# A change to a kernel

A Trainium2 kernel in raw Bass. Each change is traced through the code before it is run; then its result is given, and at the end why.

## The inputs

From the reference program:

~~~python
kernel_name = 'mk_macaron_d1_jaxref_r8_ccf4f0'
~~~

The reference program's inputs, by name, type and shape:

~~~text
L0_attn_y: float32 [1, 2048, 128]
L0_attn_Wq: float32 [1024, 128]
L0_attn_bq: float32 [1024]
L0_attn_Wk: float32 [1024, 128]
L0_attn_bk: float32 [1024]
L0_attn_Wv: float32 [1024, 128]
L0_attn_bv: float32 [1024]
L0_attn_Wo: float32 [128, 1024]
L0_attn_bo: float32 [128]
L0_ffn_w_gate: float32 [352, 128]
L0_ffn_w_up: float32 [352, 128]
L0_ffn_w_down: float32 [128, 352]
~~~

## The kernel

This version passes the check below. Parts that the changes do not touch are left out, as marked.

~~~python
from contextlib import ExitStack
import math
import concourse.bass as bass
from concourse import mybir
F32, F16, BF16, I32 = mybir.dt.float32, mybir.dt.float16, mybir.dt.bfloat16, mybir.dt.int32
ALU, ACT, AX = mybir.AluOpType, mybir.ActivationFunctionType, mybir.AxisListType
P = 128
N, D = 2048, 128
H, DK = 16, 64
E = H * DK
FF = 352
QB = 16
T = N // P
PAIRS = H // 2
FC = 3
FREM = FF - 2 * P
WS = 256.0
VW = 2 * DK + 1
QW = 512
# ... lines 20 to 25 left out
RING = 4
KB4 = N // QW
MXH = T * KB4
OFF = 8
PRE = 2 * OFF
LNP = math.log(256.0)
# ... lines 32 to 38 stand in the diff
        def sb(name, shape, dt):
            return ctx.enter_context(nc.sbuf_tensor(name, shape, dt))
        def sem(name):
            return ctx.enter_context(nc.semaphore(name))
# ... lines 43 to 45 left out
        k_hi, k_lo = dram("k_hi", [E, N], F16), dram("k_lo", [E, N], F16)
        v_all = dram("v_all", [P, T, H, VW], F16)
        x = sb("x", [P, T, D], F32)
# ... lines 49 to 57 stand in the diff
        ln_s = sb("ln_s", [P, 6, T], F32)
        amax = sb("amax", [P, T * D // QB], F32)
        qscale = sb("qscale", [P, T * D // QB], F32)
        qinv = sb("qinv", [P, T * D // QB], F32)
# ... lines 62 to 67 stand in the diff
        top = {}
        def phase(name):
            top[name] = 0
            def take(n, dt=F32):
                words = n if dt == F32 else (n + 1) // 2
                a = top[name]
                top[name] += (words + 7) // 8 * 8
                assert top[name] <= ARENA, (name, top[name] * 4)
# ... lines 76 to 86 stand in the diff
        ht = A(2 * FC * P)
# ... lines 88 to 137 stand in the diff
        down_done, res_done = sem("down_done"), sem("res_done")
        xnt_done, xhi_done, xlo_done = sem("xnt_done"), sem("xhi_done"), sem("xlo_done")
        wsplit = sem("wsplit")
        ones_set = sem("ones_set")
# ... lines 142 to 148 stand in the diff
        v_in = [sem("v_in0"), sem("v_in1")]
        m_in = [sem("m_in0"), sem("m_in1")]
        mrow_in = [sem("mrow_in0"), sem("mrow_in1")]
        scores, exps, split_v, split_p, pv = sem("scores"), sem("exps"), sem("split_v"), sem("split_p"), sem("pv")
        ring_full, ring_free = sem("ring_full"), sem("ring_free")
        mneg_ready = sem("mneg_ready")
        ocopy, post = sem("ocopy"), sem("post")
        o_turned, ot_ready, oproj, yt_ready, y_turned, y_added = (
            sem("o_turned"), sem("ot_ready"), sem("oproj"), sem("yt_ready"), sem("y_turned"), sem("y_added"))
        out_sem = sem("out_sem")
        block = ctx.enter_context(nc.Block())
# ... lines 160 to 165 stand in the diff
            at = 2 * (j + OFF)
            par = 1 if at < MXH else (0 if at < 2 * MXH else 1)
            return [(par, (at + i) % MXH) for i in range(2)]
        TURN = (HS - OFF, PS - OFF)
        RING0 = MXH + 1 + PRE
        RINGP = 2 * MXH + 2
        @block.sync
        def _(sp):
            sp.dma_start(x[:, :, :], x_rows).then_inc(x_in, 16)
            for c in range(2):
                sp.dma_start(tiles(wraw[:, 0:3 * P], FC)[:, c, :], w_gate[c * P:(c + 1) * P, :]).then_inc(w_in, 16)
                sp.dma_start(tiles(wraw[:, 3 * P:6 * P], FC)[:, c, :], w_up[c * P:(c + 1) * P, :]).then_inc(w_in, 16)
# ... lines 178 to 210 stand in the diff
                sp.dma_start(mq[DK:P, a, :], q_lo[r, :]).then_inc(m_in[a], 16)
                sp.dma_start(mk[0:DK, a, :], k_hi[r, :]).then_inc(m_in[a], 16)
                sp.dma_start(mk[DK:P, a, :], k_hi[r, :]).then_inc(m_in[a], 16)
            def load_set(row, a):
                r = bass.ds(row, DK)
                sp.dma_start(ka[0:DK, a, :], k_hi[r, :]).then_inc(set_in[a], 16)
                sp.dma_start(ka[DK:P, a, :], k_hi[r, :]).then_inc(set_in[a], 16)
                sp.dma_start(qa[0:DK, a, :], q_hi[r, :]).then_inc(set_in[a], 16)
                sp.dma_start(qa[DK:P, a, :], q_lo[r, :]).then_inc(set_in[a], 16)
                sp.dma_start(kb[0:DK, a, :], k_lo[r, :]).then_inc(set_in[a], 16)
                sp.dma_start(qb[0:DK, a, :], q_hi[r, :]).then_inc(set_in[a], 16)
            def load_v(n, a):
                sp.dma_start(vs[:, a, :, :], v_all[:, :, bass.ds(n, 1), :].rearrange("p t o c -> p t (o c)")
                             ).then_inc(v_in[a], 16)
# ... lines 225 to 257 stand in the diff
                sp.dma_start(out_rows[:, bass.ds(2 * i, 2), :], x[:, bass.ds(2 * i, 2), :]).then_inc(out_sem, 16)
# ... lines 259 to 265 stand in the diff
            nc.gpsimd.memset(ident[:, :], 0.0).then_inc(ident_ready, 1)
            pool.wait_ge(ident_ready, 1)
            nc.gpsimd.affine_select(out=ident[:, :], in_=ident[:, :], compare_op=ALU.not_equal, fill=1.0, base=0,
# ... lines 269 to 274 stand in the diff
                nc.gpsimd.tensor_tensor(pl[:, r, 0:PQ], pf[:, r, 0:PQ], pf[:, r, 0:PQ].bitcast(BF16)[:, 1::2],
                                        ALU.subtract).then_inc(split_p, 1)
            for s in range(LEAD):
                split(s, 0)
            with pool.Fori(0, PAIRS - 1, 1) as p:
                for j in range(PS):
# ... lines 281 to 286 stand in the diff
                act.wait_ge(sqrt_in, k + 1)
                nc.scalar.activation(ln_s[:, 1, :], ln_s[:, 0, :], ACT.Sqrt).then_inc(sqrt_out, 1)
# ... lines 289 to 301 stand in the diff
                nc.scalar.activation(h4[0:FREM, :, 2 * P:3 * P], ps[0:FREM, 5:7, 2 * P:3 * P],
                                     ACT.Copy).then_inc(ht_ready, 1)
            def ffn(k):
                copy_x(PAIRS * k)
                silu(PAIRS * k)
                with act.Fori(0, PAIRS - 1, 1) as i:
                    copy_x(PAIRS * k + i + 1)
                    silu(PAIRS * k + i + 1)
                    copy_h(PAIRS * k + i)
# ... lines 311 to 318 stand in the diff
            square_root(1)
            for c in range(4):
                act.wait_ge(xnt_done, c + 1)
# ... lines 322 to 330 stand in the diff
                    if s == 0:
                        act.wait_ge(qf_done, CREDIT + 2 * i + 1)
                        act.wait_ge(qk_out[0], DMA_CREDIT + 32 * i)
# ... lines 334 to 344 stand in the diff
                if s >= RING:
                    act.wait_ge(pv, CREDIT + g - RING + 1)
                elif not (isinstance(p, int) and p == 0):
                    act.wait_ge(pv, CREDIT + PS * p + s - RING + 1)
                nc.scalar.activation(pf[:, s % RING, :].rearrange("p (b c) -> p b c", b=2),
                                     ps[:, 2 * (s % 2):2 * (s % 2) + 2, :], ACT.Exp, scale=DK ** -0.5,
                                     bias=lnp_col[:, 0:1]).then_inc(exps, 1)
# ... lines 352 to 372 left out
            with act.Fori(0, 4, 1) as b:
                for c in range(PAIRS):
                    act.wait_ge(o_turned, PAIRS * b + c + 1)
                    if c >= 2:
                        act.wait_ge(oproj, CREDIT + PAIRS * b + c - 1)
                    else:
                        act.wait_ge(oproj, CREDIT + PAIRS * b)
# ... lines 380 to 386 stand in the diff
        def _(dve):
            done = [0]
            def link(ins):
                done[0] += 1
                ins.then_inc(straight, 1)
                dve.wait_ge(straight, done[0])
# ... lines 393 to 395 left out
            def norm(k, dst):
                for t in range(T):
                    loose(nc.vector.bn_stats(stats[:, t, :], x[:, t, :]))
                dve.wait_ge(straight, done[0])
                for t in range(T):
                    loose(nc.vector.bn_aggr(mv[:, t, :], stats[:, t, :]))
                dve.wait_ge(straight, done[0])
                var, root, inv, quo, both, rstd = (ln_s[:, i, :] for i in range(6))
                nc.vector.tensor_scalar(var, mv[:, :, 1], EPS, None, ALU.add).then_inc(sqrt_in, 1)
                dve.wait_ge(sqrt_out, k + 1)
                link(nc.vector.reciprocal(inv, root))
                link(nc.vector.tensor_tensor(quo, var, inv, ALU.mult))
                link(nc.vector.tensor_tensor(both, quo, root, ALU.add))
                link(nc.vector.tensor_scalar(both, both, 0.5, None, ALU.mult))
                link(nc.vector.reciprocal(rstd, both))
                for t in range(T):
                    loose(nc.vector.tensor_scalar(dst[:, t * D:(t + 1) * D], x[:, t, :], mv[:, t, 0:1],
                                                  rstd[:, t:t + 1], ALU.subtract, ALU.mult))
                dve.wait_ge(straight, done[0])
            def quantise(chain, src, codes, m, inv, scale, am, n):
                blocks = lambda a: a[:, 0:n].rearrange("p (b c) -> p b c", c=QB)
                nb = n // QB
                wide = lambda a: a[:, 0:nb].unsqueeze(2).broadcast_to([P, nb, QB])
# ... lines 419 to 425 left out
                chain(nc.vector.tensor_scalar(m[:, 0:n], m[:, 0:n], 1.0, MAGIC, ALU.max, ALU.mult))
                chain(nc.vector.tensor_tensor(codes[:, 0:n], codes[:, 0:n], m[:, 0:n], ALU.add))
# ... lines 428 to 459 stand in the diff
                nc.vector.scalar_tensor_tensor(out=xx, in0=tiles(ps[:, 7, 0:2 * D], 2), scalar=0.5, in1=xx,
                                               op0=ALU.mult, op1=ALU.add).then_inc(res_done, 1)
# ... lines 462 to 483 stand in the diff
            nb = WALL // QB
            nc.vector.tensor_tensor(wdq.rearrange("p (b c) -> p b c", c=QB),
# ... lines 486 to 491 stand in the diff
            norm(1, xn_b)
# ... lines 493 to 502 stand in the diff
                                        xt_hi[:, c * QW:(c + 1) * QW], ALU.subtract).then_inc(xlo_done, 1)
            with dve.Fori(0, PAIRS, 1) as i:
                for s in range(2):
                    dve.wait_ge(qk_out[s], DMA_CREDIT + 32 * i)
                    if s == 1:
                        dve.wait_ge(qf_done, CREDIT + 2 * i + 2)
# ... lines 509 to 545 stand in the diff
                nc.vector.tensor_copy(mrow[:, par, :], ps[0:T, 6 + ring_slot(ring, p), 0:P]).then_inc(ring_free, 1)
            def split(s, p):
                r = s % RING
                dve.wait_ge(exps, PS * p + s + 1)
                nc.vector.tensor_tensor(pl[:, r, PQ:2 * QW], pf[:, r, PQ:2 * QW],
                                        pf[:, r, PQ:2 * QW].bitcast(BF16)[:, 1::2],
                                        ALU.subtract).then_inc(split_v, 1)
            def normalise(u, p):
# ... lines 554 to 566 left out
                chain(nc.vector.tensor_tensor(n3, o3, rs.unsqueeze(2).broadcast_to([P, 4, DK]), ALU.mult))
                b, a = u % UNITS, u // UNITS
                cols = bass.ds(P * p + DK * a, DK)
# ... lines 570 to 577 stand in the diff
            for s in range(VLEAD):
                split(s, 0)
            def pair(p, last):
                ring = 0
# ... lines 582 to 600 left out
            with dve.Fori(0, 4, 1) as b:
                dve.wait_ge(y_turned, CREDIT + b + 1)
                xx = x[:, bass.ds(4 * b, 4), :]
                nc.vector.tensor_tensor(xx, tiles(ps[:, 3, :], 4), xx, ALU.add).then_inc(y_added, 1)
            dve.wait_ge(y_added, CREDIT + 4)
            ffn(1)
        @block.tensor
        def _(pe):
            pe.wait_ge(ident_ready, 3)
# ... lines 610 to 615 left out
            for c in range(FC):
                r = P if c < 2 else FREM
# ... lines 618 to 639 stand in the diff
                        r = P if c < 2 else FREM
                        last = nc.tensor.transpose(ps[0:r, 5 + t, c * P:(c + 1) * P],
                                                   hs_[:, t * FF + c * P:t * FF + c * P + r], ident[:, :])
                last.then_inc(h_turned, 1)
            def down(g):
                pe.wait_ge(ht_ready, CREDIT + 2 * (g + 1))
                pe.wait_ge(res_done, CREDIT + g)
                for t in range(2):
                    for c in range(FC):
                        r = P if c < 2 else FREM
                        last = nc.tensor.matmul(ps[:, 7, t * D:(t + 1) * D],
                                                ht[0:r, (t * FC + c) * P:(t * FC + c + 1) * P], wd_t[0:r, c, :],
                                                start=(c == 0), stop=(c == FC - 1))
# ... lines 653 to 668 stand in the diff
            for c in range(4):
                for t in range(4):
                    last = nc.tensor.transpose(ps[:, c, t * P:(t + 1) * P],
# ... lines 672 to 681 stand in the diff
                        o = ps[:, 4 * s + b, :]
                        nc.tensor.matmul(o, w_hi[:, w], xt_hi[:, tok], start=True, stop=False)
                        nc.tensor.matmul(o, w_hi[:, w], xt_lo[:, tok], start=False, stop=False)
# ... lines 685 to 693 stand in the diff
                        w = slice(2 * E + c * QW, 2 * E + (c + 1) * QW)
                        nc.tensor.matmul(o, xt_hi[:, tok], w_hi[:, w], start=True, stop=False)
# ... lines 696 to 715 stand in the diff
                g = PS * p + s
# ... lines 717 to 731 left out
            def weigh(j, i, p):
# ... lines 733 to 741 left out
                for q in range(4):
                    cols = slice(i * QW + q * P, i * QW + (q + 1) * P)
# ... lines 744 to 748 left out
                    last = nc.tensor.matmul(o[:, DK:VW], pl[:, r, cols], vt[:, DK:VW], start=False,
# ... lines 750 to 758 stand in the diff
                max_block(1, m, MXH + 1 + m, None)
# ... lines 760 to 762 left out
            def pair(p, last):
                ring = 0
# ... lines 765 to 786 left out
            with pe.Fori(0, 4, 1) as b:
# ... lines 788 to 807 left out
                for t in range(4):
                    last = nc.tensor.transpose(ps[:, 3, t * P:(t + 1) * P], yt[:, t * P:(t + 1) * P], ident[:, :])
# ... lines 810 to 812 left out
def kernel(L0_attn_y, L0_attn_Wq, L0_attn_bq, L0_attn_Wk, L0_attn_bk, L0_attn_Wv, L0_attn_bv, L0_attn_Wo,
# ... lines 814 to 817 left out
    lay = np.ascontiguousarray
    arrays = {
# ... lines 820 to 826 stand in the diff
    args = [nc.dram_tensor(f"in_{n}", arrays[n].shape, mybir.dt.from_np(arrays[n].dtype), kind="ExternalInput").ap()
# ... lines 828 to 832 left out
~~~

## The check

Each version is built for the chip and then run in the instruction-level simulator with its race detector on. The run must end, and the outputs must be finite and agree with the reference within bounds. A version can fail by a data race, a semaphore race, a deadlock, NaN or inf, wrong values, a read of memory that it has not written, or a refusal by the build. The simulator fills memory that was never written with NaN and refuses most reads of bytes that still belong to an earlier tile.

## Change 1, to the kernel above

~~~diff
--- before.py
+++ after.py
@@ -32,7 +32,7 @@
 PQ = 6 * P
 MAGIC = 1.5 * 2.0 ** 22
 EPS = 1e-5
-CREDIT, DMA_CREDIT = 1, 16
+CREDIT, DMA_CREDIT = 2, 16
 def macaron_kernel(nc, y, wq_t, wk_t, wv_t, wo_t, bq, bk, bv, bo, w_gate, w_up, w_down, out):
     ctx = ExitStack()
     with ctx:
@@ -49,9 +49,11 @@
         ident = sb("ident", [P, P], F32)
         ident16 = sb("ident16", [P, P], F16)
         bo_col = sb("bo_col", [P, 1], F32)
+        bv_col = sb("bv_col", [P, PAIRS], F32)
+        bo_all = sb("bo_all", [P, 1], F32)
         wo_sb = sb("wo_sb", [P, PAIRS, D], F32)
-        wg_t = sb("wg_t", [P, FF], F32)
-        wu_t = sb("wu_t", [P, FF], F32)
+        gu_hi = sb("gu_hi", [P, 2, FF], F16)
+        gu_lo = sb("gu_lo", [P, 2, FF], F16)
         wd_t = sb("wd_t", [P, FC, D], F32)
         stats = sb("stats", [P, T, 6], F32)
         mv = sb("mv", [P, T, 2], F32)
@@ -62,6 +64,7 @@
         mrow = sb("mrow", [T, 2, P], F16)
         mneg = sb("mneg", [P, 2, T], F32)
         mx = sb("mx", [P, 2, MXH], F32)
+        mx8 = sb("mx8", [P, 8], F32)
         lnp_col = sb("lnp_col", [P, 1], F32)
         ARENA = 183000 // 4
         arena = sb("arena", [P, ARENA], F32)
@@ -76,11 +79,46 @@
                 v = arena[:, a:a + words]
                 return v if dt == F32 else v.bitcast(dt)
             return take
-        A = phase("ffn")
-        xn = A(T * D)
-        t1, t2, t3 = A(T * D), A(T * D), A(T * D)
-        xs = A(2 * P)
-        xt = A(2 * P)
+        OUT_AREA = T * E
+        def area(name, start):
+            take = phase(name)
+            top[name] = start
+            return take
+        C = area("o", 0)
+        o_hi = C(T * E, F16).rearrange("p (t e) -> p t e", t=T)
+        o_lo = C(T * E, F16).rearrange("p (t e) -> p t e", t=T)
+        B = area("proj", 0)
+        xn_b = B(T * D)
+        xt_hi, xt_lo = B(N, F16), B(N, F16)
+        w_hi, w_lo = B(3 * E, F16), B(3 * E, F16)
+        wf = B(3 * E)
+        bqk = B(2 * PAIRS)
+        v_st = [B(H * VW + 1, F16)[:, 0:H * VW] for _ in range(2)]
+        assert top["proj"] <= OUT_AREA == top["o"]
+        C = area("att", OUT_AREA)
+        qa, ka, qb, kb, mq, mk = (C(2 * N, F16) for _ in range(6))
+        vs = C(2 * T * VW, F16).rearrange("p (a t c) -> p a t c", a=2, t=T)
+        pf_, pl_ = C(RING * 2 * QW), C(RING * 2 * QW, F16)
+        oc = C(4 * VW)
+        rs = C(4)
+        on = C(4 * DK)
+        on2 = C(4 * DK)
+        ot = [C(QW), C(QW)]
+        yt = C(QW)
+        qf = [pf_[:, s * N:(s + 1) * N] for s in range(2)]
+        s_hi = [pl_[:, s * N:(s + 1) * N] for s in range(2)]
+        s_lo = [qa[:, s * N:(s + 1) * N] for s in range(2)]
+        pf = pf_.rearrange("p (r c) -> p r c", r=RING)
+        pl = pl_.rearrange("p (r c) -> p r c", r=RING)
+        halves = lambda a: a.rearrange("p (a n) -> p a n", a=2)
+        qa, ka = halves(qa), halves(ka)
+        qb, kb = halves(qb), halves(kb)
+        mq, mk = halves(mq), halves(mk)
+        A = area("ffn", OUT_AREA)
+        xn, t1, t2 = A(T * D), A(T * D), A(T * D)
+        xs = A(2 * D)
+        xs_hi, xs_lo = A(T * D, F16), A(T * D, F16)
+        xt = A(4 * P, F16)
         sil = A(2 * FF)
         hbuf, hm, hq = A(2 * FF), A(2 * FF), A(2 * FF)
         hs_ = A(2 * FF)
@@ -88,50 +126,15 @@
         hsc = A(3 * 2 * FF // QB)
         WALL = 2 * FC * P + FF
         wraw, wdq = A(WALL), A(WALL)
-        B = phase("proj")
-        xn_b = B(T * D)
-        assert top["proj"] == T * D
-        xt_hi, xt_lo = B(N, F16), B(N, F16)
-        w_hi, w_lo = B(3 * E, F16), B(3 * E, F16)
-        wf = B(3 * E)
-        bqk = B(2 * PAIRS)
-        bv_b = B(E)
-        qf = [B(N) for _ in range(2)]
-        s_hi = [B(N, F16) for _ in range(2)]
-        s_lo = [B(N, F16) for _ in range(2)]
-        vf = [B(E) for _ in range(2)]
-        v_st = [B(H * VW + 1, F16)[:, 0:H * VW] for _ in range(2)]
-        C = phase("att")
-        o_hi = C(T * E, F16).rearrange("p (t e) -> p t e", t=T)
-        o_lo = C(T * E, F16).rearrange("p (t e) -> p t e", t=T)
-        qa = C(2 * N, F16).rearrange("p (a n) -> p a n", a=2)
-        ka = C(2 * N, F16).rearrange("p (a n) -> p a n", a=2)
-        qb = C(2 * N, F16).rearrange("p (a n) -> p a n", a=2)
-        kb = C(2 * N, F16).rearrange("p (a n) -> p a n", a=2)
-        mq = C(2 * N, F16).rearrange("p (a n) -> p a n", a=2)
-        mk = C(2 * N, F16).rearrange("p (a n) -> p a n", a=2)
-        vs = C(2 * T * VW, F16).rearrange("p (a t c) -> p a t c", a=2, t=T)
-        pf = C(RING * 2 * QW).rearrange("p (r c) -> p r c", r=RING)
-        pl = C(RING * 2 * QW, F16).rearrange("p (r c) -> p r c", r=RING)
-        oc = C(4 * VW)
-        rs = C(4)
-        on = C(4 * DK)
-        on2 = C(4 * DK)
-        top["out"] = top["att"]
-        def Dt(n, dt=F32):
-            a = top["out"]
-            words = n if dt == F32 else n // 2
-            top["out"] += (words + 7) // 8 * 8
-            assert top["out"] <= ARENA, top["out"] * 4
-            return arena[:, a:a + words]
-        ot = [Dt(QW), Dt(QW)]
-        yt = Dt(QW)
         ps = ctx.enter_context(nc.psum_tensor("ps", [P, 8, 512], F32))
-        x_in, w_in, p_in = sem("x_in"), sem("w_in"), sem("p_in")
+        x_in, w_in, p_in, o_in = sem("x_in"), sem("w_in"), sem("p_in"), sem("o_in")
         ident_ready = sem("ident_ready")
         straight = sem("straight")
         sqrt_in, sqrt_out = sem("sqrt_in"), sem("sqrt_out")
         w_quant, w_turned, w_copied = sem("w_quant"), sem("w_turned"), sem("w_copied")
+        gu_hi_done, gu_lo_done, bias_done, bias_added = (
+            sem("gu_hi_done"), sem("gu_lo_done"), sem("bias_done"), sem("bias_added"))
+        x_codes, pool_chain = sem("x_codes"), sem("pool_chain")
         xs_ready, x_turned, xt_ready = sem("xs_ready"), sem("x_turned"), sem("xt_ready")
         gu_done, sil_done, mul_done = sem("gu_done"), sem("sil_done"), sem("mul_done")
         h_chain, hq_ready, h_turned, ht_ready = sem("h_chain"), sem("hq_ready"), sem("h_turned"), sem("ht_ready")
@@ -142,7 +145,7 @@
         proj_done, qf_done, qlo_done = sem("proj_done"), sem("qf_done"), sem("qlo_done")
         qk_hi = [sem("q_hi_done"), sem("k_hi_done")]
         qk_out = [sem("q_out"), sem("k_out")]
-        vproj_done, vf_done, vhi_done, vlo_done = sem("vproj_done"), sem("vf_done"), sem("vhi_done"), sem("vlo_done")
+        vproj_done, vhi_done, vlo_done, mx_moved = sem("vproj_done"), sem("vhi_done"), sem("vlo_done"), sem("mx_moved")
         v_out = [sem("v_out0"), sem("v_out1")]
         pads = sem("pads")
         set_in = [sem("set_in0"), sem("set_in1")]
@@ -160,6 +163,7 @@
         x_rows = y.rearrange("o (t p) d -> p (o t) d", p=P)
         out_rows = out.rearrange("o (t p) d -> p (o t) d", p=P)
         xflat = x[:, :, :].rearrange("p t d -> p (t d)")
+        HCH = 9
         def tiles(a, n):
             return a.rearrange("p (t c) -> p t c", t=n)
         def max_work(j):
@@ -178,33 +182,19 @@
             sp.dma_start(wraw[0:FREM, 2 * P:3 * P], w_gate[2 * P:FF, :]).then_inc(w_in, 16)
             sp.dma_start(wraw[0:FREM, 5 * P:6 * P], w_up[2 * P:FF, :]).then_inc(w_in, 16)
             sp.dma_start(wraw[:, 6 * P:WALL], w_down).then_inc(w_in, 16)
-            sp.dma_start(wo_sb[:, :, :], wo_t.rearrange("(c p) d -> p c d", p=P)).then_inc(w_in, 16)
-            sp.dma_start(bo_col[:, :], bo).then_inc(w_in, 16)
-            sp.wait_ge(res_done, CREDIT + PAIRS)
-            sp.wait_ge(down_done, CREDIT + PAIRS)
-            sp.wait_ge(ht_ready, CREDIT + 2 * PAIRS)
-            sp.wait_ge(sil_done, PAIRS)
             for i, w in enumerate((wq_t, wk_t, wv_t)):
                 sp.dma_start(wf[:, i * E:(i + 1) * E], w).then_inc(p_in, 16)
             sp.dma_start(bqk[:, 0:PAIRS], bq).then_inc(p_in, 16)
             sp.dma_start(bqk[:, PAIRS:2 * PAIRS], bk).then_inc(p_in, 16)
-            sp.dma_start(bv_b, bv.partition_broadcast(P)).then_inc(p_in, 16)
+            sp.dma_start(wo_sb[:, :, :], wo_t.rearrange("(c p) d -> p c d", p=P)).then_inc(o_in, 16)
+            sp.dma_start(bo_col[:, :], bo).then_inc(o_in, 16)
+            sp.dma_start(bv_col[:, :], bv).then_inc(o_in, 16)
             with sp.Fori(0, PAIRS, 1) as i:
                 for s, (hi, lo) in enumerate(((q_hi, q_lo), (k_hi, k_lo))):
                     sp.wait_ge(qk_hi[s], i + 1)
                     sp.dma_start(hi[bass.ds(i * P, P), :], s_hi[s]).then_inc(qk_out[s], 16)
                     sp.wait_ge(qlo_done, CREDIT + 2 * i + s + 1)
                     sp.dma_start(lo[bass.ds(i * P, P), :], s_lo[s]).then_inc(qk_out[s], 16)
-            with sp.Fori(0, T // 2, 1) as i:
-                for s in range(2):
-                    sp.wait_ge(vlo_done, CREDIT + 2 * i + s + 1)
-                    sp.dma_start(v_all[:, bass.ds(2 * i + s, 1), :, :].rearrange("p o h c -> p (o h c)"),
-                                 v_st[s]).then_inc(v_out[s], 16)
-            for s in range(2):
-                sp.wait_ge(qk_out[s], DMA_CREDIT + 32 * PAIRS)
-                sp.wait_ge(v_out[s], DMA_CREDIT + 16 * T // 2)
-            sp.wait_ge(vproj_done, T)
-            sp.wait_ge(proj_done, 2 * PAIRS)
             def load_m(row, a):
                 r = bass.ds(row, DK)
                 sp.dma_start(mq[0:DK, a, :], q_hi[r, :]).then_inc(m_in[a], 16)
@@ -225,33 +215,42 @@
             def store_mrow(a):
                 sp.dma_start(qb[DK:DK + 1, a, :].rearrange("o (t p) -> o t p", t=T), mrow[:, a, :]
                              ).then_inc(mrow_in[a], 16)
+            for s in range(2):
+                sp.wait_ge(qk_out[s], DMA_CREDIT + 32 * PAIRS)
             load_m(0, 0)
             load_m(DK, 1)
             sp.wait_ge(pads, 2)
             load_set(0, 0)
+            load_set(DK, 1)
+            with sp.Fori(0, T // 2, 1) as i:
+                for s in range(2):
+                    sp.wait_ge(vlo_done, CREDIT + 2 * i + s + 1)
+                    sp.dma_start(v_all[:, bass.ds(2 * i + s, 1), :, :].rearrange("p o h c -> p (o h c)"),
+                                 v_st[s]).then_inc(v_out[s], 16)
+            for s in range(2):
+                sp.wait_ge(v_out[s], DMA_CREDIT + 16 * T // 2)
             load_v(0, 0)
-            load_set(DK, 1)
             load_v(1, 1)
-            sp.wait_ge(ring_free, MXH + 1)
+            sp.wait_ge(ring_free, CREDIT + MXH + 1)
             store_mrow(0)
             with sp.Fori(0, PAIRS - 1, 1) as p:
                 row = sp.snap(p * P + P)
                 sp.wait_ge(ring_full, RING0 - PRE + RINGP * p)
                 load_m(row, 0)
-                sp.wait_ge(ring_free, RING0 + RINGP * p + MXH - PRE + 1)
+                sp.wait_ge(ring_free, CREDIT + RING0 + RINGP * p + MXH - PRE + 1)
                 store_mrow(1)
                 load_m(row + DK, 1)
                 sp.wait_ge(scores, PS * p + HS)
                 load_set(row, 0)
                 sp.wait_ge(pv, CREDIT + PS * p + HS)
                 load_v(2 * p + 2, 0)
-                sp.wait_ge(ring_free, RING0 + RINGP * p + MXH - PRE + 1 + MXH + 1)
+                sp.wait_ge(ring_free, CREDIT + RING0 + RINGP * p + MXH - PRE + 1 + MXH + 1)
                 store_mrow(0)
                 sp.wait_ge(scores, PS * p + PS)
                 load_set(row + DK, 1)
                 sp.wait_ge(pv, CREDIT + PS * p + PS)
                 load_v(2 * p + 3, 1)
-            sp.wait_ge(ring_free, RING0 + RINGP * (PAIRS - 1) + MXH - PRE + 1)
+            sp.wait_ge(ring_free, CREDIT + RING0 + RINGP * (PAIRS - 1) + MXH - PRE + 1)
             store_mrow(1)
             with sp.Fori(0, PAIRS, 1) as i:
                 sp.wait_ge(res_done, CREDIT + PAIRS + i + 1)
@@ -259,7 +258,9 @@
             sp.wait_ge(out_sem, 16 * PAIRS)
         @block.gpsimd
         def _(pool):
-            for s in (down_done, ht_ready, res_done, qlo_done, qf_done, vlo_done, vf_done, oproj, y_turned, yt_ready, y_added, ot_ready, pv, post, ocopy):
+            for s in (down_done, ht_ready, res_done, qlo_done, qf_done, vlo_done, oproj, y_turned, yt_ready,
+                      y_added, ot_ready, pv, post, ocopy, h_turned, hq_ready, h_chain, mx_moved,
+                      ring_free):
                 pool.sem_inc(s, CREDIT)
             for s in (*qk_out, *v_out):
                 pool.sem_inc(s, DMA_CREDIT)
@@ -269,6 +270,39 @@
                                     pattern=[[-1, P]], channel_multiplier=1).then_inc(ident_ready, 1)
             pool.wait_ge(ident_ready, 2)
             nc.gpsimd.tensor_copy(ident16[:, :], ident[:, :]).then_inc(ident_ready, 1)
+            pool.wait_ge(p_in, 16 * 5)
+            nc.gpsimd.tensor_scalar(wf, wf, WS, 1.0, ALU.mult, ALU.mult).then_inc(wsplit, 1)
+            pool.wait_ge(wsplit, 1)
+            nc.gpsimd.tensor_copy(w_hi, wf).then_inc(wsplit, 1)
+            pool.wait_ge(wsplit, 2)
+            nc.gpsimd.tensor_tensor(w_lo, wf, w_hi, ALU.subtract).then_inc(wsplit, 1)
+            def ffn(k):
+                pool.wait_ge(x_codes, k + 1)
+                XB = 2 * D // QB
+                for i in range(PAIRS):
+                    n = 3 * (PAIRS * k + i)
+                    cols = slice(i * 2 * D, (i + 1) * 2 * D)
+                    blocks = lambda a: a.rearrange("p (b c) -> p b c", c=QB)
+                    scale = qscale[:, i * XB:(i + 1) * XB].unsqueeze(2).broadcast_to([P, XB, QB])
+                    nc.gpsimd.tensor_tensor(blocks(xs_hi[:, cols]), blocks(t1[:, cols]), scale, ALU.mult
+                                            ).then_inc(pool_chain, 1)
+                    pool.wait_ge(pool_chain, n + 1)
+                    nc.gpsimd.tensor_tensor(blocks(xs), blocks(t1[:, cols]), scale, ALU.mult
+                                            ).then_inc(pool_chain, 1)
+                    pool.wait_ge(pool_chain, n + 2)
+                    nc.gpsimd.tensor_tensor(xs_lo[:, cols], xs, xs_hi[:, cols], ALU.subtract
+                                            ).then_inc(pool_chain, 1)
+                    pool.wait_ge(pool_chain, n + 3)
+                HB = 2 * FF // QB
+                with pool.Fori(0, PAIRS, 1) as i:
+                    g = PAIRS * k + i
+                    pool.wait_ge(h_turned, CREDIT + g)
+                    pool.wait_ge(h_chain, CREDIT + (g + 1) * HCH)
+                    nc.gpsimd.tensor_tensor(hs_.rearrange("p (b c) -> p b c", c=QB),
+                                            hq.rearrange("p (b c) -> p b c", c=QB),
+                                            hsc[:, HB:2 * HB].unsqueeze(2).broadcast_to([P, HB, QB]), ALU.mult
+                                            ).then_inc(hq_ready, 1)
+            ffn(0)
             def split(s, p):
                 r = s % RING
                 pool.wait_ge(exps, PS * p + s + 1)
@@ -281,6 +315,7 @@
                     split(j + LEAD, p)
             for j in range(PS - LEAD):
                 split(j + LEAD, PAIRS - 1)
+            ffn(1)
         @block.scalar
         def _(act):
             def square_root(k):
@@ -289,13 +324,13 @@
             def copy_x(g):
                 act.wait_ge(x_turned, g + 1)
                 act.wait_ge(gu_done, g)
-                nc.scalar.activation(xt, ps[:, 0, 0:2 * P], ACT.Copy).then_inc(xt_ready, 1)
+                nc.scalar.activation(xt, ps[:, 0, :], ACT.Copy).then_inc(xt_ready, 1)
             def silu(g):
                 act.wait_ge(gu_done, g + 1)
                 act.wait_ge(mul_done, g)
-                nc.scalar.activation(tiles(sil, 2), ps[:, 1:5:2, 0:FF], ACT.Silu).then_inc(sil_done, 1)
+                nc.scalar.activation(tiles(sil, 2), ps[:, 1:5:2, 0:FF], ACT.Silu, scale=1.0 / WS).then_inc(sil_done, 1)
             def copy_h(g):
-                act.wait_ge(h_turned, g + 1)
+                act.wait_ge(h_turned, CREDIT + g + 1)
                 act.wait_ge(down_done, CREDIT + g)
                 h4 = ht.rearrange("p (t c) -> p t c", t=2)
                 nc.scalar.activation(h4[:, :, 0:2 * P], ps[:, 5:7, 0:2 * P], ACT.Copy).then_inc(ht_ready, 1)
@@ -311,8 +346,7 @@
                 copy_h(PAIRS * k + PAIRS - 1)
             square_root(0)
             act.wait_ge(w_turned, 1)
-            nc.scalar.activation(wg_t[:, :], ps[:, 0, 0:FF], ACT.Copy).then_inc(w_copied, 1)
-            nc.scalar.activation(wu_t[:, :], ps[:, 1, 0:FF], ACT.Copy).then_inc(w_copied, 1)
+            nc.scalar.activation(gu_hi[:, :, :], ps[:, 0:2, 0:FF], ACT.Copy, scale=WS).then_inc(gu_hi_done, 1)
             nc.scalar.activation(wd_t[:, 0:2, :], tiles(ps[:, 2, 0:2 * P], 2), ACT.Copy).then_inc(w_copied, 1)
             nc.scalar.activation(wd_t[0:FREM, 2, :], ps[0:FREM, 2, 2 * P:3 * P], ACT.Copy).then_inc(w_copied, 1)
             ffn(0)
@@ -322,9 +356,8 @@
                 nc.scalar.activation(xt_hi[:, c * QW:(c + 1) * QW], ps[:, c, :], ACT.Copy).then_inc(xhi_done, 1)
             with act.Fori(0, PAIRS, 1) as i:
                 for s in range(2):
-                    act.wait_ge(p_in, 16 * 6)
                     act.wait_ge(proj_done, 2 * i + s + 1)
-                    act.wait_ge(qlo_done, CREDIT + 2 * i)
+                    act.wait_ge(qlo_done, CREDIT + 2 * i + s - 1)
                     nc.scalar.activation(qf[s].rearrange("p (b c) -> p b c", b=4), ps[:, 4 * s:4 * s + 4, :],
                                          ACT.Identity, scale=1.0 / WS, bias=bqk[:, bass.ds(s * PAIRS + i, 1)]
                                          ).then_inc(qf_done, 1)
@@ -334,11 +367,12 @@
                         nc.scalar.activation(s_hi[0], qf[0], ACT.Copy).then_inc(qk_hi[0], 1)
             with act.Fori(0, T // 2, 1) as i:
                 for s in range(2):
-                    act.wait_ge(vf_done, CREDIT + 2 * i + s + 1)
+                    act.wait_ge(vproj_done, 2 * i + s + 1)
                     act.wait_ge(v_out[s], DMA_CREDIT + 16 * i)
                     act.wait_ge(ones_set, 2)
                     nc.scalar.activation(v_st[s].rearrange("p (h c) -> p h c", h=H)[:, :, DK:2 * DK],
-                                         vf[s].rearrange("p (h c) -> p h c", h=H), ACT.Copy).then_inc(vhi_done, 1)
+                                         ps[:, 2 * s:2 * s + 2, :].rearrange("p b (h c) -> p (b h) c", c=DK),
+                                         ACT.Copy, scale=1.0 / WS).then_inc(vhi_done, 1)
             def exp(s, p):
                 g = PS * p + s
                 act.wait_ge(scores, g + 1)
@@ -380,7 +414,7 @@
                     nc.scalar.activation(ot[c % 2], ps[:, c % 2, :], ACT.Copy).then_inc(ot_ready, 1)
                 act.wait_ge(oproj, CREDIT + PAIRS * b + PAIRS)
                 act.wait_ge(y_turned, CREDIT + b)
-                nc.scalar.activation(yt, ps[:, 2, :], ACT.Identity, bias=bo_col[:, 0:1]).then_inc(yt_ready, 1)
+                nc.scalar.activation(yt, ps[:, 2, :], ACT.Identity, bias=bo_all[:, 0:1]).then_inc(yt_ready, 1)
             square_root(2)
             ffn(1)
         @block.vector
@@ -428,32 +462,25 @@
                 chain(nc.vector.tensor_tensor(codes[:, 0:n], codes[:, 0:n], m[:, 0:n], ALU.subtract))
             def wide(a, nb):
                 return a.unsqueeze(2).broadcast_to([P, nb, QB])
-            XB, HB = 2 * D // QB, 2 * FF // QB
-            def take_x(g, i):
-                dve.wait_ge(x_turned, g)
-                nc.vector.tensor_tensor(xs.rearrange("p (b c) -> p b c", c=QB),
-                                        t1[:, bass.ds(i * 2 * D, 2 * D)].rearrange("p (b c) -> p b c", c=QB),
-                                        wide(qscale[:, bass.ds(i * XB, XB)], XB), ALU.mult).then_inc(xs_ready, 1)
-            HCH = 9
+            HB = 2 * FF // QB
             def gate(g):
                 dve.wait_ge(sil_done, g + 1)
-                dve.wait_ge(hq_ready, g)
-                nc.vector.tensor_tensor(tiles(hbuf, 2), tiles(sil, 2), ps[:, 2:5:2, 0:FF], ALU.mult
-                                        ).then_inc(mul_done, 1)
+                dve.wait_ge(h_chain, CREDIT + g * HCH)
+                nc.vector.scalar_tensor_tensor(out=tiles(hbuf, 2), in0=ps[:, 2:5:2, 0:FF], scalar=1.0 / WS,
+                                               in1=tiles(sil, 2), op0=ALU.mult, op1=ALU.mult
+                                               ).then_inc(mul_done, 1)
             def quant_h(g):
                 n = [0]
                 def chain(ins):
                     n[0] += 1
                     ins.then_inc(h_chain, 1)
-                    dve.wait_ge(h_chain, g * HCH + n[0])
+                    dve.wait_ge(h_chain, CREDIT + g * HCH + n[0])
+                    if n[0] == 1:
+                        dve.wait_ge(hq_ready, CREDIT + g)
                 dve.wait_ge(mul_done, g + 1)
                 am, sc, iv = (hsc[:, i * HB:(i + 1) * HB] for i in range(3))
                 quantise(chain, hbuf, hq, hm, iv, sc, am, 2 * FF)
                 assert n[0] == HCH
-                dve.wait_ge(h_turned, g)
-                nc.vector.tensor_tensor(hs_.rearrange("p (b c) -> p b c", c=QB),
-                                        hq.rearrange("p (b c) -> p b c", c=QB), wide(sc, HB), ALU.mult
-                                        ).then_inc(hq_ready, 1)
             def residual(g, i):
                 dve.wait_ge(down_done, CREDIT + g + 1)
                 xx = x[:, bass.ds(2 * i, 2), :]
@@ -462,22 +489,17 @@
             def ffn(k):
                 norm(2 * k, xn)
                 quantise(link, xn, t1, t2, qinv, qscale, amax, T * D)
+                dve.sem_inc(x_codes, 1)
                 g0 = PAIRS * k
-                take_x(g0, 0)
-                take_x(g0 + 1, 1)
                 gate(g0)
                 quant_h(g0)
-                with dve.Fori(0, PAIRS - 2, 1) as i:
-                    take_x(g0 + i + 2, i + 2)
+                with dve.Fori(0, PAIRS - 1, 1) as i:
                     gate(g0 + i + 1)
+                    quant_h(g0 + i + 1)
                     residual(g0 + i, i)
-                    quant_h(g0 + i + 1)
-                gate(g0 + PAIRS - 1)
-                residual(g0 + PAIRS - 2, PAIRS - 2)
-                quant_h(g0 + PAIRS - 1)
                 residual(g0 + PAIRS - 1, PAIRS - 1)
             nc.vector.memset(lnp_col[:, :], LNP).then_inc(pads, 1)
-            dve.wait_ge(w_in, 16 * 9)
+            dve.wait_ge(w_in, 16 * 7)
             link(nc.vector.memset(wraw[FREM:P, 2 * P:3 * P], 0.0))
             link(nc.vector.memset(wraw[FREM:P, 5 * P:6 * P], 0.0))
             quantise(link, wraw, t1, t2, qinv, qscale, amax, WALL)
@@ -486,6 +508,11 @@
                                     t1[:, 0:WALL].rearrange("p (b c) -> p b c", c=QB),
                                     wide(qscale[:, 0:nb], nb), ALU.mult).then_inc(w_quant, 1)
             dve.wait_ge(w_quant, 1)
+            dve.wait_ge(gu_hi_done, 1)
+            nc.vector.scalar_tensor_tensor(out=gu_lo[:, :, :], in0=ps[:, 0:2, 0:FF], scalar=WS, in1=gu_hi[:, :, :],
+                                           op0=ALU.mult, op1=ALU.subtract).then_inc(gu_lo_done, 1)
+            dve.wait_ge(bias_done, 1)
+            nc.vector.tensor_tensor(bo_all[:, :], bo_col[:, :], ps[:, 7, 0:1], ALU.add).then_inc(bias_added, 1)
             dve.wait_ge(x_in, 16)
             ffn(0)
             dve.wait_ge(res_done, CREDIT + PAIRS)
@@ -493,14 +520,11 @@
             for s in range(2):
                 nc.vector.memset(v_st[s].rearrange("p (h c) -> p h c", h=H)[:, :, 2 * DK:VW], 1.0
                                  ).then_inc(ones_set, 1)
-            dve.wait_ge(p_in, 16 * 6)
-            link(nc.vector.tensor_scalar(w_hi, wf, WS, None, ALU.mult))
-            nc.vector.scalar_tensor_tensor(out=w_lo, in0=wf, scalar=WS, in1=w_hi, op0=ALU.mult,
-                                           op1=ALU.subtract).then_inc(wsplit, 1)
             for c in range(4):
                 dve.wait_ge(xhi_done, c + 1)
                 nc.vector.tensor_tensor(xt_lo[:, c * QW:(c + 1) * QW], ps[:, c, :],
                                         xt_hi[:, c * QW:(c + 1) * QW], ALU.subtract).then_inc(xlo_done, 1)
+            KS = 3 * P * 4
             with dve.Fori(0, PAIRS, 1) as i:
                 for s in range(2):
                     dve.wait_ge(qk_out[s], DMA_CREDIT + 32 * i)
@@ -509,37 +533,20 @@
                         nc.vector.tensor_copy(s_hi[1], qf[1]).then_inc(qk_hi[1], 1)
                     dve.wait_ge(qk_hi[s], i + 1)
                     nc.vector.tensor_tensor(s_lo[s], qf[s], s_hi[s], ALU.subtract).then_inc(qlo_done, 1)
-            with dve.Fori(0, T // 2, 1) as i:
-                for s in range(2):
-                    dve.wait_ge(vproj_done, 2 * i + s + 1)
-                    dve.wait_ge(vlo_done, CREDIT + 2 * i)
-                    nc.vector.scalar_tensor_tensor(out=vf[s].rearrange("p (b c) -> p b c", b=2),
-                                                   in0=ps[:, 2 * s:2 * s + 2, :], scalar=1.0 / WS,
-                                                   in1=bv_b.rearrange("p (b c) -> p b c", b=2),
-                                                   op0=ALU.mult, op1=ALU.add).then_inc(vf_done, 1)
-                    dve.wait_ge(vhi_done, 2 * i + s + 1)
-                    v3 = v_st[s].rearrange("p (h c) -> p h c", h=H)
-                    nc.vector.tensor_tensor(v3[:, :, 0:DK], vf[s].rearrange("p (h c) -> p h c", h=H),
-                                            v3[:, :, DK:2 * DK], ALU.subtract).then_inc(vlo_done, 1)
-            for s in range(2):
-                dve.wait_ge(qk_out[s], DMA_CREDIT + 32 * PAIRS)
-                dve.wait_ge(v_out[s], DMA_CREDIT + 16 * T // 2)
-            dve.wait_ge(vproj_done, T)
-            dve.wait_ge(proj_done, 2 * PAIRS)
             link(nc.vector.memset(kb[DK:P, :, :], 0.0))
             loose(nc.vector.memset(kb[DK:DK + 1, :, :], 1.0))
             link(nc.vector.memset(qb[DK:P, :, :], 0.0))
             nc.vector.memset(rs, 0.0).then_inc(pads, 1)
-            def block_max(par, m, ring, p):
+            def block_max(par, m, ring, p, to=None):
                 at = RING0 + RINGP * p + ring if p is not None else ring
                 dve.wait_ge(ring_full, at + 1)
-                nc.vector.tensor_reduce(mx[:, par, m:m + 1], ps[:, 6 + ring_slot(ring, p), :], AX.X, ALU.max
+                nc.vector.tensor_reduce(mx[:, par, m:m + 1] if to is None else to, ps[:, 6 + ring_slot(ring, p), :], AX.X, ALU.max
                                         ).then_inc(ring_free, 1)
             def ring_slot(ring, p):
                 return (ring + (RING0 if p is not None else 0)) % 2
             def row_of_max(par, ring, p, n):
                 at = RING0 + RINGP * p + ring if p is not None else ring
-                dve.wait_ge(ring_free, at)
+                dve.wait_ge(ring_free, CREDIT + at)
                 nc.vector.tensor_reduce(mneg[:, par, :], mx[:, par, :].rearrange("p (q k) -> p q k", k=KB4),
                                         AX.X, ALU.max, negate=True).then_inc(mneg_ready, 1)
                 dve.wait_ge(ring_full, at + 1)
@@ -570,8 +577,25 @@
                 chain(nc.vector.tensor_copy(o_hi[:, 4 * b:4 * b + 4, cols], n3))
                 chain(nc.vector.tensor_tensor(o_lo[:, 4 * b:4 * b + 4, cols], n3, o_hi[:, 4 * b:4 * b + 4, cols],
                                               ALU.subtract))
-            for m in range(MXH):
-                block_max(0, m, m, None)
+            with dve.Fori(0, T // 2, 1) as i:
+                dve.wait_ge(mx_moved, CREDIT + i)
+                for s in range(2):
+                    for m in range(4):
+                        dve.wait_ge(ring_full, 8 * i + 4 * s + m + 1)
+                        nc.vector.tensor_reduce(mx8[:, 4 * s + m:4 * s + m + 1], ps[:, 6 + m % 2, :], AX.X, ALU.max
+                                                ).then_inc(ring_free, 1)
+                        if m == 1:
+                            dve.wait_ge(v_out[s], DMA_CREDIT + 16 * i)
+                            dve.wait_ge(vhi_done, 2 * i + s + 1)
+                            v3 = v_st[s].rearrange("p (h c) -> p h c", h=H)
+                            nc.vector.scalar_tensor_tensor(
+                                out=v3[:, :, 0:DK], in0=ps[:, 2 * s:2 * s + 2, :].rearrange(
+                                    "p b (h c) -> p (b h) c", c=DK), scalar=1.0 / WS, in1=v3[:, :, DK:2 * DK],
+                                op0=ALU.mult, op1=ALU.subtract).then_inc(vlo_done, 1)
+                dve.wait_ge(ring_free, CREDIT + 8 * i + 8)
+                nc.vector.tensor_scalar(mx[:, 0, bass.ds(8 * i, 8)], mx8[:, :], 1.0, None, ALU.mult
+                                        ).then_inc(mx_moved, 1)
+            dve.wait_ge(mx_moved, CREDIT + T // 2)
             row_of_max(0, MXH, None, 0)
             for m in range(PRE):
                 block_max(1, m, MXH + 1 + m, None)
@@ -618,22 +642,28 @@
                 last = nc.tensor.transpose(ps[0:r, 2, c * P:(c + 1) * P],
                                            wdq[:, 6 * P + c * P:6 * P + c * P + r], ident[:, :])
             last.then_inc(w_turned, 1)
-            def turn_x(g):
-                pe.wait_ge(xs_ready, g + 1)
+            def turn_x(g, i):
+                pe.wait_ge(pool_chain, 3 * (g + 1))
                 pe.wait_ge(xt_ready, g)
-                for t in range(2):
-                    last = nc.tensor.transpose(ps[:, 0, t * P:(t + 1) * P], xs[:, t * P:(t + 1) * P], ident[:, :])
+                for h, part in enumerate((xs_hi, xs_lo)):
+                    for t in range(2):
+                        last = nc.tensor.matmul(ps[:, 0, (2 * h + t) * P:(2 * h + t + 1) * P],
+                                                part[:, bass.ds(i * 2 * D + t * D, D)], ident16[:, :],
+                                                start=True, stop=True)
                 last.then_inc(x_turned, 1)
             def gate_up(g):
                 pe.wait_ge(xt_ready, g + 1)
                 pe.wait_ge(mul_done, g)
                 for t in range(2):
-                    for w, wt in enumerate((wg_t, wu_t)):
-                        last = nc.tensor.matmul(ps[:, 1 + 2 * t + w, 0:FF], xt[:, t * P:(t + 1) * P], wt[:, :],
-                                                start=True, stop=True)
+                    hi, lo = xt[:, t * P:(t + 1) * P], xt[:, (2 + t) * P:(3 + t) * P]
+                    for a, b, first, final in ((hi, gu_hi, True, False), (hi, gu_lo, False, False),
+                                               (lo, gu_hi, False, True)):
+                        for w in range(2):
+                            last = nc.tensor.matmul(ps[:, 1 + 2 * t + w, 0:FF], a, b[:, w, :],
+                                                    start=first, stop=final)
                 last.then_inc(gu_done, 1)
             def turn_h(g):
-                pe.wait_ge(hq_ready, g + 1)
+                pe.wait_ge(hq_ready, CREDIT + g + 1)
                 pe.wait_ge(ht_ready, CREDIT + 2 * g)
                 for t in range(2):
                     for c in range(FC):
@@ -653,16 +683,23 @@
                 last.then_inc(down_done, 1)
             def ffn(k):
                 g0 = PAIRS * k
-                turn_x(g0)
+                turn_x(g0, 0)
                 gate_up(g0)
                 with pe.Fori(0, PAIRS - 1, 1) as i:
-                    turn_x(g0 + i + 1)
+                    turn_x(g0 + i + 1, i + 1)
                     gate_up(g0 + i + 1)
                     turn_h(g0 + i)
                     down(g0 + i)
                 turn_h(g0 + PAIRS - 1)
                 down(g0 + PAIRS - 1)
-            pe.wait_ge(w_copied, 4)
+            pe.wait_ge(o_in, 16 * 3)
+            for c in range(PAIRS):
+                last = nc.tensor.matmul(ps[:, 7, 0:1], wo_sb[:, c, :], bv_col[:, c:c + 1], start=(c == 0),
+                                        stop=(c == PAIRS - 1))
+            last.then_inc(bias_done, 1)
+            pe.wait_ge(w_copied, 2)
+            pe.wait_ge(gu_lo_done, 1)
+            pe.wait_ge(bias_added, 1)
             ffn(0)
             pe.wait_ge(res_done, CREDIT + PAIRS)
             pe.wait_ge(ones_set, 1)
@@ -672,10 +709,10 @@
                                                xn_b[:, (4 * c + t) * D:(4 * c + t + 1) * D], ident[:, :])
                 last.then_inc(xnt_done, 1)
             pe.wait_ge(xlo_done, 4)
-            pe.wait_ge(wsplit, 1)
+            pe.wait_ge(wsplit, 3)
             with pe.Fori(0, PAIRS, 1) as i:
                 for s in range(2):
-                    pe.wait_ge(qf_done, CREDIT + 2 * i)
+                    pe.wait_ge(qf_done, CREDIT + 2 * i + s - 1)
                     for b in range(4):
                         w = bass.ds(i * P + s * E, P)
                         tok = slice(b * QW, (b + 1) * QW)
@@ -685,9 +722,10 @@
                         last = nc.tensor.matmul(o, w_lo[:, w], xt_hi[:, tok], start=False, stop=True)
                     last.then_inc(proj_done, 1)
             pe.wait_ge(qf_done, CREDIT + 2 * PAIRS)
+            pe.wait_ge(m_in[0], 64)
             with pe.Fori(0, T // 2, 1) as i:
                 for s in range(2):
-                    pe.wait_ge(vf_done, CREDIT + 2 * i)
+                    pe.wait_ge(vlo_done, CREDIT + 2 * i + s - 1)
                     tok = bass.ds(i * 2 * P + s * P, P)
                     for c in range(2):
                         o = ps[:, 2 * s + c, :]
@@ -696,20 +734,24 @@
                         nc.tensor.matmul(o, xt_hi[:, tok], w_lo[:, w], start=False, stop=False)
                         last = nc.tensor.matmul(o, xt_lo[:, tok], w_hi[:, w], start=False, stop=True)
                     last.then_inc(vproj_done, 1)
-            pe.wait_ge(vf_done, CREDIT + T)
+                    for m in range(4):
+                        pe.wait_ge(ring_free, CREDIT + 8 * i + 4 * s + m - 1)
+                        nc.tensor.matmul(ps[:, 6 + m % 2, :], mq[:, 0, tok], mk[:, 0, m * QW:(m + 1) * QW],
+                                         start=True, stop=True).then_inc(ring_full, 1)
+            pe.wait_ge(vlo_done, CREDIT + T)
             def slot(ring, p):
                 return 6 + (ring + (RING0 if p is not None else 0)) % 2
             def at(ring, p):
                 return RING0 + RINGP * p + ring if p is not None else ring
             def max_block(par, m, ring, p):
                 if p is not None or ring >= 2:
-                    pe.wait_ge(ring_free, at(ring, p) - 1)
+                    pe.wait_ge(ring_free, CREDIT + at(ring, p) - 1)
                 nc.tensor.matmul(ps[:, slot(ring, p), :], mq[:, par, (m // KB4) * P:(m // KB4 + 1) * P],
                                  mk[:, par, (m % KB4) * QW:(m % KB4 + 1) * QW], start=True, stop=True
                                  ).then_inc(ring_full, 1)
             def turn_max(par, ring, p, n):
                 pe.wait_ge(mneg_ready, n + 1)
-                pe.wait_ge(ring_free, at(ring, p) - 1)
+                pe.wait_ge(ring_free, CREDIT + at(ring, p) - 1)
                 nc.tensor.matmul(ps[0:T, slot(ring, p), 0:P], mneg[:, par, :], ident[:, :], start=True, stop=True
                                  ).then_inc(ring_full, 1)
             def score(s, i, p):
@@ -750,9 +792,6 @@
                                             stop=(k == STEPS - 1 and i == 1), skip_group_check=True)
                 if i == 1:
                     last.then_inc(pv, 1)
-            pe.wait_ge(m_in[0], 64)
-            for m in range(MXH):
-                max_block(0, m, m, None)
             turn_max(0, MXH, None, 0)
             pe.wait_ge(m_in[1], 64)
             for m in range(PRE):
@@ -820,7 +859,7 @@
         "y": lay(L0_attn_y), "wq_t": lay(np.asarray(L0_attn_Wq).T), "wk_t": lay(np.asarray(L0_attn_Wk).T),
         "wv_t": lay(np.asarray(L0_attn_Wv).T), "wo_t": lay(np.asarray(L0_attn_Wo).T),
         "bq": lay(np.asarray(L0_attn_bq).reshape(PAIRS, P).T), "bk": lay(np.asarray(L0_attn_bk).reshape(PAIRS, P).T),
-        "bv": lay(L0_attn_bv), "bo": lay(np.asarray(L0_attn_bo).reshape(D, 1)),
+        "bv": lay(np.asarray(L0_attn_bv).reshape(PAIRS, P).T), "bo": lay(np.asarray(L0_attn_bo).reshape(D, 1)),
         "w_gate": lay(L0_ffn_w_gate), "w_up": lay(L0_ffn_w_up), "w_down": lay(L0_ffn_w_down),
     }
     nc = bacc.Bacc("TRN2", target_bir_lowering=False, num_devices=1)
~~~

### Trace

1. Hunks in order.
- `CREDIT` goes 1→2.
- New `bv_col`, `bo_all`, `gu_hi`, `gu_lo`, `mx8`; `wg_t` and `wu_t` go.
- Arena re-laid: `o` and `proj` from word 0, `att` and `ffn` from 16384.
- Semaphores added: `o_in`, `gu_hi_done`, `gu_lo_done`, `bias_done`, `bias_added`, `x_codes`, `pool_chain`, `mx_moved`; `vf_done` goes.
- SP: early weight loads, `load_m`/`load_set` before the V stores, `ring_free` waits plus CREDIT.
- Pool: more credits, weight split, X and H rescaling.
- ACT: `xt` F16 with 512 columns, scaled Silu, V hi straight from PSUM.
- DVE: new gate, quantise and residual order, bias fold, V lo mixed with max blocks through `mx8`.
- PE: F16 hi/lo gate/up, bias matmul, max blocks inside the V loop.
- Host: `bv` becomes [P, PAIRS].

2. Arena words. `o`: 8192+8192=16384. `proj`: 2048+1024+1024+1536+1536+3072+16+2·1040=12336, so the assert holds. `att`: 16384+6·2048+2064+4096+2048+520+8+512+1536=39456. `ffn` ends at 31752. ARENA is 45750. SBUF growth outside it is under 100 bytes, since the `gu` pair has the bytes of the old pair.

3. Do the early `wf` and `bqk` loads clobber anything? They lie at 7168..10256, below every `ffn` buffer, so dropping the SP waits is harmless. Counts: `w_in` has 4+3=7 DMAs and a wait of 16*7; `p_in` has 5 and 16*5; `o_in` has 3 and 16*3. ACT reads `bqk` without a `p_in` wait, but `proj_done` follows `pe.wait_ge(wsplit, 3)`, which follows Pool's `p_in` wait.

4. Pool weight split: scale in place, wait 1, copy to `w_hi`, wait 2, subtract. PE waits for 3. Operands are all SBUF.

5. Does `dve.sem_inc(x_codes, 1)` fire before the codes land? It is not attached to an engine instruction. The preceding `quantise(link, ...)` waits on `straight` after each chained operation, so the last write is complete. Lines 419-425 are left out; those visible all go through `chain`.

6. Pool X part: n=0 gives waits 1,2,3; i=7 gives 22,23,24; k=1 starts at n=24. PE `turn_x(g)` waits 3(g+1): 3, 24, 27. `xs` is reused only after n+3. `xs_hi` and `xs_lo` each hold 2048 halves. The four matmuls into bank 0 fill 512 columns and none accumulates, so repeated start flags lose nothing. ACT copies 512 columns to a 512-half `xt`.

7. `gate_up`: banks 1..4, each with hi·hi (start), hi·lo, lo·hi (stop). Interleaved groups are in different banks, so the Trainium skill's PSUM page rule on two open groups in a bank does not bite. Scale: weights ×256; Silu takes 1/WS and the up product takes 1/WS. `gu_lo` reads banks 0,1 after `gu_hi_done`; ACT is then in bank 2. PE enters the FFN after `w_copied` 2, `gu_lo_done` and `bias_added`, covering banks 0..2 and 7.

8. H chain, g=0: `gate` needs `h_chain`≥2, the credit. Nine links reach 11; Pool waits 2+9=11 and `h_turned`≥2, writes `hs_`, and `hq_ready` becomes 3; PE waits 3. g=1: `gate` needs 11; after its first link DVE needs `hq_ready`≥3, so Pool has read `hq` and the scale. Could the first link overwrite either? Its line is left out; only the later `codes` updates are printed. g=15: Pool waits h_chain 146, h_turned 17.

9. Cycle in the FFN? PE trip i: `gate_up(i+1)` needs gate(i); `turn_h(i)` needs Pool i, which needs quant(i) and turn(i-1); `down(i)` needs residual(i-1). DVE trip i: gate(i+1), quant(i+1), which needs Pool i, then residual(i). Each need points backward. For trip 6, down(6) needs residual(5), which DVE issues in its trip 5 after quant(6), fed by PE trip 5's gate_up(6). No cycle.

10. Q/K loop, unit n=2i+s: PE waits `qf_done`≥2+n-1. n=0 gives 1, n=1 gives 2, n=2 gives 3, meaning the copy of unit 0 out of the same four banks; n=15 gives 16, unit 13. ACT's `qlo_done` wait has the same form for `qf[s]`. That is the reason for CREDIT 2. It arrives as one increment, and real increments depend on the credit waits, so different increments cannot meet a wait in another order.

11. Aliases: `qf` in `pf_` touches old `wdq` (30632..31752), last read before `w_turned`. `s_lo` in `qa` covers `xn`, a DVE-only buffer. `load_m` hits `xt`, `sil`, `hbuf`, `hq`, `hs_`; SP first waits `qk_out`≥16+256, which follows the whole first FFN. `load_set` overwrites `s_lo` after those same DMA waits and after `pads` 2. The `kb`/`qb` memsets avoid `qa`, `pf_` and `pl_`, so outstanding Q/K stores are untouched.

12. V and max loop. PE i=0,s=0: `vlo_done`≥1, banks 0,1; then `ring_free`≥1,2,3,4 for m=0..3 in banks 6,7,6,7. Block r waits 2+r-1, so block r-2 is freed. DVE takes m=0,1, then V lo after `vhi_done` 1, then m=2,3. ACT and DVE read the V banks in turn, not together. i=4,s=1: r=36..39, ring_full 37..40. i=7,s=1: r=60..63, total 64. PE's next V(s) needs `vlo` of unit n-2; ACT and DVE writes to `v_st` both wait `v_out`≥16+16i. SP reaches the V stores after `pads`, which DVE gives before its loop, and `m_in[0]` reaches 64 before that, so nothing circles.

13. `mx8`: column 4s+m; DVE waits `ring_free`≥2+8i+8 before the move and `mx_moved`≥2+i before reuse. Tile 2i+s, chunk m lands at 8i+4s+m, the index `MXH` blocks had. Then `row_of_max` waits 2+64, bank 6, matching `turn_max`; SP's first store waits 2+65.

14. Bias: `bv_col[p,c]`=bv[128c+p], matching `wo_sb[p,c,:]`, so bank 7 holds Wo·bv; softmax weights sum to one, so adding it to `bo_all` replaces the V bias. One PSUM operand only. The V rearrange `p b (h c) -> p (b h) c` has strides 512=8·64, so it merges legally.

15. `o_hi`/`o_lo` overwrite `proj`: the first writes follow `pv`, hence `vlo_done` 2+16 and the final `v_out` waits before `load_v`. The second FFN's Pool writes over `kb` follow `x_codes` 2, after `y_added`. `ring_free` uses in the printed lines all gained CREDIT; left-out pair bodies are not guessed at.

16. Weighing: no fault found. The riskiest new access is Pool reading `hq` and the scale while DVE starts the next quantisation; `dve.wait_ge(hq_ready, CREDIT + g)` after link 1 closes it, provided the unseen first link writes neither. The remaining doubt is that line. The forecast is a pass.

Verdict before the run: it passes the check (chance of passing: 85 in 100).

### Result

The version deadlocked.

~~~text
DeadlockException: Deadlock detected!
simulate(): machine quiescent with 33 timeline(s) still parked — deadlock:
  core 0 I-1683: parked on SemWait { wait: SyncWait { sync_type: semaphore, id: 111, ant_name: Some("gu_hi_done"), wait_mode: sem_ge_imm, wait_value: Some(1), wait_reg: None }, receive_overhead_ns: 7 }
  core 0 I-302: parked on SemWait { wait: SyncWait { sync_type: semaphore, id: 115, ant_name: Some("x_codes"), wait_mode: sem_ge_imm, wait_value: Some(1), wait_reg: None }, receive_overhead_ns: 35 }
[cut]
~~~

## Trying a fix

The message parks one instruction on `gu_hi_done` at 1 and another on `x_codes` at 1; the rest is cut. The new `dve.wait_ge(gu_hi_done, 1)` stands before `ffn(0)` on DVE. The increment it needs comes from ACT's `gu_hi` copy, which stands behind `square_root(0)`. That call waits for `sqrt_in` at 1, given only in `norm(0, xn)` inside DVE's `ffn(0)`. So each engine waits for the other, and Pool waits for `x_codes`, raised later in that `ffn(0)`. Before the change DVE had no wait on ACT's weight copies there. A repair can let ACT make the copy without first needing DVE's norm. Moving `square_root(0)` behind the copies does so; moving DVE's subtraction behind the norm would instead need `ffn` opened up. `square_root(1)` and `square_root(2)` have no such wait before their norms.

~~~diff
--- before.py
+++ after.py
@@ -345,9 +345,9 @@
                     copy_h(PAIRS * k + i)
                 copy_h(PAIRS * k + PAIRS - 1)
-            square_root(0)
             act.wait_ge(w_turned, 1)
             nc.scalar.activation(gu_hi[:, :, :], ps[:, 0:2, 0:FF], ACT.Copy, scale=WS).then_inc(gu_hi_done, 1)
             nc.scalar.activation(wd_t[:, 0:2, :], tiles(ps[:, 2, 0:2 * P], 2), ACT.Copy).then_inc(w_copied, 1)
             nc.scalar.activation(wd_t[0:FREM, 2, :], ps[0:FREM, 2, 2 * P:3 * P], ACT.Copy).then_inc(w_copied, 1)
+            square_root(0)
             ffn(0)
             square_root(1)
~~~

ACT's copies now need only `w_turned`, which PE gives from the quantised weights, so `gu_hi_done` reaches 1, DVE enters `norm(0, xn)`, and `square_root(0)` then answers `sqrt_in`. No count or buffer changes, and ACT still takes the root before its own `ffn(0)`. The bias wait needs only `o_in` and PE. The remaining risk is a race or a wrong value further on, which the early stop hid in a large change. Chance of passing: 77 in 100.

The patched version passed the check.

The run confirms that the cycle is gone, and the check found no second fault behind it; the patched version was not run on a chip. The patch cures the fault with the whole change kept. It orders the first square root behind both `wd_t` copies as well. A place just after the `gu_hi` copy would also break the cycle, and would leave those copies behind the root.

## Why change 1 failed

The deciding rule comes from the code: each engine's stream passes its waits in program order, so an increment that stands behind a wait cannot come before that wait is met. Before the change these lines were safe because PE alone waited for ACT's weight copies, while DVE went on to its norm. A chip would hang as well (not run): the Trainium skill's page on debugging hangs names an unsatisfiable set of semaphore waits as a usual cause.

The trace in hindsight. No step followed DVE's and ACT's prologues against each other. Step 7 used `gu_hi_done` only to order accesses to banks 0 and 1: "`gu_lo` reads banks 0,1 after `gu_hi_done`". It assumed that the increment would come. Step 9 asked about a cycle only inside the FFN, step 12 only around the V loop, and step 14 checked the bias arithmetic without asking whether DVE reaches it. Step 16 is false in its conclusion: it found no fault, forecast a pass and placed the remaining doubt in the unseen first link of the quantisation.

The context lines of the diff and its new lines, read side by side for the two engines up to their first `ffn(0)`, were enough to find the fault, together with the lines of `square_root` and `norm` in the kernel listing that wait for `sqrt_in` and raise it.

Step 11 also left the end of `xs_lo`, `hm` and the first words of `ht` out of what `load_m` covers. Its `qk_out` wait covers those too.

To carry over. When a change adds a wait on another engine's result, list what that engine waits for ahead of the increment, and check that the waiting engine has issued its own share of it before the new wait, in the prologue as well as in the loops.
